# A change to a kernel

A Trainium2 kernel in Tile for eight cores. Each change is traced through the code before it is run; then its result is given, and at the end why.

## The inputs

From the reference program:

~~~python
kernel_name = 'mk_xattn_ffn_d1_seqx_r8_8a40aa'
~~~

The reference program's inputs, by name, type and shape, before any split over the cores:

~~~text
x: bfloat16 [4, 256, 128]
ctx_768: bfloat16 [4, 256, 96]
L0_xattn_q_w: bfloat16 [128, 128]
L0_xattn_q_b: bfloat16 [128]
L0_xattn_kv_w: bfloat16 [96, 256]
L0_xattn_kv_b: bfloat16 [256]
L0_xattn_proj_w: bfloat16 [128, 128]
L0_xattn_proj_b: bfloat16 [128]
L0_ffn_ln1_w: bfloat16 [128]
L0_ffn_ln2_w: bfloat16 [128]
L0_ffn_Wq: bfloat16 [128, 128]
L0_ffn_bq: bfloat16 [128]
L0_ffn_Wk: bfloat16 [128, 32]
L0_ffn_bk: bfloat16 [32]
L0_ffn_Wv: bfloat16 [128, 32]
L0_ffn_bv: bfloat16 [32]
L0_ffn_qn_w: bfloat16 [8]
L0_ffn_kn_w: bfloat16 [8]
L0_ffn_Wg: bfloat16 [8, 8]
L0_ffn_bg: bfloat16 [8]
L0_ffn_Wo: bfloat16 [128, 128]
L0_ffn_bo: bfloat16 [128]
L0_ffn_Wr: bfloat16 [128, 8]
L0_ffn_br: bfloat16 [8]
L0_ffn_W1: bfloat16 [8, 128, 512]
L0_ffn_b1: bfloat16 [8, 512]
L0_ffn_W2: bfloat16 [8, 256, 128]
L0_ffn_b2: bfloat16 [8, 128]
~~~

## The kernel

This version passes the check below. Lines that stand in the diff are not repeated here, as marked.

~~~python
# ... lines 1 to 4 stand in the diff
F32 = mybir.dt.float32
BF = mybir.dt.bfloat16
HF = mybir.dt.float16
U32 = mybir.dt.uint32
AF = mybir.ActivationFunctionType
OP = mybir.AluOpType
AX = mybir.AxisListType
NEG = -1.0e30
SC = 8.0 ** -0.5
def input_shard_spec():
    ab = ("core_a", "core_b")
    return {"x": (ab, "hbm", None), "ctx_768": (ab, None, None)}
def _core_table():
    inv = 1.0 / 10000.0 ** (np.arange(0, 8, 2, dtype=np.float32) / 8)
    t = np.arange(256, dtype=np.float32)
    f = t[:, None] * inv[None, :].astype(np.float32)
    c, s = np.cos(f), np.sin(f)
    tab = np.zeros((8, 128, 20), np.float32)
    for r in range(8):
        h = r % 2
        cc, ss = c[h * 128:(h + 1) * 128], s[h * 128:(h + 1) * 128]
        tab[r, :, 0:4] = cc
# ... lines 27 to 310 stand in the diff
        nc.vector.tensor_copy(oT2[:], p_oT2[:])
        p_wg = PS([128, 9], F32, "p_wg")
        nc.tensor.matmul(p_wg[:], e8[:], wg[:], start=True, stop=True)
        wgb = T([128, 16, 8], HF, "wgb")
        nc.vector.tensor_tensor(wgb[:], blk.rearrange("p (h d) -> p h d", d=8), p_wg[:, 0:8].unsqueeze(1).to_broadcast([128, 16, 8]), OP.mult)
        bgh = T([128, 1], F32, "bgh")
        nc.vector.tensor_scalar(bgh[:], p_wg[:, 8:9], 0.5, None, OP.mult)
        wof = T([128, 128], BF, "wof")
        nc.gpsimd.tensor_scalar(wof[:], wo[:], 0.5, None, OP.mult)
        p_g = PS([128, 128], F32, "p_g")
        nc.tensor.matmul(p_g[:], wgb[:].rearrange("p h d -> p (h d)"), oT2[:], start=True, stop=True)
        th = T([128, 128], F32, "th")
        nc.scalar.activation(th[:], p_g[:], AF.Tanh, scale=0.5, bias=bgh[:])
# ... lines 324 to 347 stand in the diff
        nc.vector.scalar_tensor_tensor(lg[:], p_lg[:], r3[:], brB[:], OP.mult, OP.add)
        mx = T([128, 8], F32, "mx")
        nc.vector.max(mx[:], lg[:])
        ix = T([128, 8], U32, "ix")
# ... lines 352 to 379 stand in the diff
            nc.tensor.matmul(p_u[:], hm[:, e, :], w1[:, e, :], start=False, stop=(e == 7))
        t2 = T([128, 256], F32, "t2")
        nc.scalar.activation(t2[:], p_u[:, 256:512], AF.Tanh, scale=0.5)
        act = T([128, 256], BF, "act")
        nc.vector.scalar_tensor_tensor(act[:], t2[:], 1.0, p_u[:, 0:256], OP.add, OP.mult)
        am = T([128, 2, 8, 128], BF, "am")
# ... lines 386 to 398 stand in the diff
        res = T([128, 128], BF, "res")
        nc.vector.tensor_tensor(res[:], p_y[:], xs[:], OP.add)
        fin = T([128, 8, 128], BF, "fin")
        with tc.collective(replica_groups=[list(range(8))], shared_outs=[fin[:]], sems=1) as cc:
            (recv,) = cc.sems
            inc = cc.remote_dma_broadcast_einops(fin[:], res[:], remote_sem=recv, repeat="R p f -> S p R f")
            cc.wait_inc(recv, inc, acquire=[fin[:]])
        nc.sync.dma_start(out=out[:, :, :].rearrange("b (h p) c -> p (b h) c", p=128), in_=fin[:])
~~~

## The check

Each version is built for the chip and then run in the instruction-level simulator with its race detector on. The run must end, and the outputs must be finite and agree with the reference within bounds. A version can fail by a data race, a semaphore race, a deadlock, NaN or inf, wrong values, a read of memory that it has not written, or a refusal by the build. The simulator fills memory that was never written with NaN and refuses most reads of bytes that still belong to an earlier tile. Tile gives a tile its slot at its first write; tiles of one tag take their slots in the order in which the code first writes them, while other ready work may be reordered; a deadlock over slots is found when the kernel is built.

## Change 1, to the kernel above

~~~diff
--- before.py
+++ after.py
@@ -1,4 +1,3 @@
-import math
 import numpy as np
 import concourse.bass as bass
 from concourse import mybir
@@ -27,284 +26,305 @@
         tab[r, :, 4:8] = cc
         tab[r, :, 8:12] = -ss
         tab[r, :, 12:16] = ss
-        tab[r, :, 16] = 0.0 if h else NEG
+        tab[r, :, 16] = float(h)
     return tab.reshape(8 * 128, 20)
-def _const_pack():
+def _small_pack():
     p = np.arange(128)
-    ident = np.eye(128, dtype=np.float32)
+    jm = ((p[:, None] // 8) % 4 == np.arange(4)[None, :]).astype(np.float32)
+    iota = np.tile(np.arange(8, dtype=np.float32), (128, 1))
+    return np.concatenate([jm, iota], axis=1)
+def _big_pack():
+    p = np.arange(128)
     causal = np.where(p[:, None] <= p[None, :], 0.0, NEG).astype(np.float32)
     block = (p[:, None] // 8 == p[None, :] // 8).astype(np.float32)
     e8 = np.zeros((128, 128), np.float32)
     e8[:8] = (np.arange(8)[:, None] == p[None, :] % 8)
-    jm = np.zeros((128, 128), np.float32)
-    jm[:4] = ((p[None, :] // 8) % 4 == np.arange(4)[:, None])
-    iota = np.tile(np.arange(8, dtype=np.float32), (128, 1))
-    delta = np.zeros((128, 512), np.float32)
-    for j in range(4):
-        delta[j, j * 128:(j + 1) * 128] = 1.0
-    return np.concatenate([ident, causal, block, e8, jm, delta, iota], axis=1)
+    return np.concatenate([causal, block, e8], axis=1)
 def kernel(tc, ins, outs):
     nc = tc.nc
     out = outs[0]
     W = lambda k: ins["L0_xattn_" + k]
     G = lambda k: ins["L0_ffn_" + k]
     row = lambda ap: ap[:].unsqueeze(0)
-    pack_np = _const_pack()
-    pack_d = nc.inline_tensor(pack_np, name="cpack")
+    col = lambda ap: ap[:].unsqueeze(1)
+    small_d = nc.inline_tensor(_small_pack(), name="csmall")
+    big_d = nc.inline_tensor(_big_pack(), name="cbig")
     core_d = nc.inline_tensor(_core_table(), name="ctab")
     with tc.sbuf_pool(name="sb", bufs=1) as sb, tc.psum_pool(name="ps", bufs=1) as ps:
         def T(shape, dt, name):
             return sb.tile(shape, dt, name=name)
         def PS(shape, dt, name, tag="mm", bufs=3):
             return ps.tile(shape, dt, name=name, tag=tag, bufs=bufs)
-        pid = nc.sync.partition_id()
+        def PSS(name):
+            return ps.tile([128, 2, 512], F32, name=name, tag="S", bufs=2)
+        nc.scalar.preload_act_table_set("natural_log_exp_and_others")
         x_sb = T([128, 128], BF, "x_sb")
         nc.sync.dma_start(out=x_sb[:], in_=ins["x"][:, :, :].rearrange("b n c -> (b n) c"))
         ctx_sb = T([128, 2, 96], BF, "ctx_sb")
-        nc.sync.dma_start(out=ctx_sb[:], in_=ins["ctx_768"][:, :, :].rearrange("b (k p) c -> p (b k) c", p=128))
-        cp = T([128, pack_np.shape[1]], F32, "cp")
-        nc.sync.dma_start(out=cp[:], in_=pack_d[:, :])
-        wq = T([128, 128], BF, "wq")
-        nc.sync.dma_start(out=wq[:], in_=W("q_w")[:, :])
+        nc.scalar.dma_start(out=ctx_sb[:], in_=ins["ctx_768"][:, :, :].rearrange("b (k p) c -> p (b k) c", p=128))
         wkv = T([97, 256], BF, "wkv")
         nc.sync.dma_start(out=wkv[0:96, :], in_=W("kv_w")[:, :])
-        nc.sync.dma_start(out=wkv[96:97, :], in_=row(W("kv_b")))
-        qb4 = T([4, 128], BF, "qb4")
-        nc.sync.dma_start(out=qb4[:], in_=row(W("q_b")).to_broadcast([4, 128]))
+        nc.scalar.dma_start(out=wkv[96:97, :], in_=row(W("kv_b")))
+        cs = T([128, 12], F32, "cs")
+        nc.sync.dma_start(out=cs[:], in_=small_d[:, :])
+        wq = T([128, 128], BF, "wq")
+        nc.scalar.dma_start(out=wq[:], in_=W("q_w")[:, :])
+        qbc = T([128, 1], BF, "qbc")
+        nc.sync.dma_start(out=qbc[:], in_=col(W("q_b")))
+        rows = T([1, 512], BF, "rows")
+        nc.sync.dma_start(out=rows[:, 0:128], in_=row(W("proj_b")))
         wp = T([128, 128], BF, "wp")
         nc.sync.dma_start(out=wp[:], in_=W("proj_w")[:, :])
-        rows = T([1, 512], BF, "rows")
-        nc.sync.dma_start(out=rows[:, 0:128], in_=row(W("proj_b")))
-        nc.sync.dma_start(out=rows[:, 128:256], in_=row(G("ln1_w")))
-        nc.sync.dma_start(out=rows[:, 256:384], in_=row(G("bo")))
-        core = T([128, 20], F32, "core")
-        nc.sync.dma_start(out=core[:], in_=core_d[bass.ds(pid * 128, 128), :])
-        wqkv = T([128, 352], BF, "wqkv")
+        wqkv = T([128, 192], BF, "wqkv")
         nc.sync.dma_start(out=wqkv[:, 0:128], in_=G("Wq")[:, :])
         nc.sync.dma_start(out=wqkv[:, 128:160], in_=G("Wk")[:, :])
         nc.sync.dma_start(out=wqkv[:, 160:192], in_=G("Wv")[:, :])
-        bqkv = T([1, 352], BF, "bqkv")
+        ln1c = T([128, 1], BF, "ln1c")
+        nc.sync.dma_start(out=ln1c[:], in_=col(G("ln1_w")))
+        bqkv = T([1, 192], BF, "bqkv")
         nc.sync.dma_start(out=bqkv[:, 0:128], in_=row(G("bq")))
         nc.sync.dma_start(out=bqkv[:, 128:160], in_=row(G("bk")))
         nc.sync.dma_start(out=bqkv[:, 160:192], in_=row(G("bv")))
         qkn = T([128, 2, 8], BF, "qkn")
         nc.sync.dma_start(out=qkn[:, 0, :], in_=row(G("qn_w")).to_broadcast([128, 8]))
         nc.sync.dma_start(out=qkn[:, 1, :], in_=row(G("kn_w")).to_broadcast([128, 8]))
+        pid = nc.sync.partition_id()
+        core = T([128, 20], F32, "core")
+        nc.sync.dma_start(out=core[:], in_=core_d[bass.ds(pid * 128, 128), :])
+        cb = T([128, 384], F32, "cb")
+        nc.sync.dma_start(out=cb[:], in_=big_d[:, :])
         wg = T([8, 9], BF, "wg")
         nc.sync.dma_start(out=wg[:, 0:8], in_=G("Wg")[:, :])
-        nc.sync.dma_start(out=wg[:, 8:9], in_=G("bg")[:].unsqueeze(1))
+        nc.sync.dma_start(out=wg[:, 8:9], in_=col(G("bg")))
         wo = T([128, 128], BF, "wo")
         nc.sync.dma_start(out=wo[:], in_=G("Wo")[:, :])
-        ln2r = T([128, 128], BF, "ln2r")
-        nc.sync.dma_start(out=ln2r[:], in_=row(G("ln2_w")).to_broadcast([128, 128]))
+        nc.sync.dma_start(out=rows[:, 128:256], in_=row(G("bo")))
         ln2c = T([128, 1], BF, "ln2c")
-        nc.sync.dma_start(out=ln2c[:], in_=G("ln2_w")[:].unsqueeze(1))
+        nc.sync.dma_start(out=ln2c[:], in_=col(G("ln2_w")))
         wr = T([128, 8], BF, "wr")
         nc.sync.dma_start(out=wr[:], in_=G("Wr")[:, :])
         brB = T([128, 8], BF, "brB")
         nc.sync.dma_start(out=brB[:], in_=row(G("br")).to_broadcast([128, 8]))
+        w1 = T([128, 8, 512], BF, "w1")
+        nc.sync.dma_start(out=w1[:], in_=G("W1")[:, :, :].rearrange("e d f -> d e f"))
+        w2 = T([128, 2, 8, 128], BF, "w2")
+        for k in range(2):
+            nc.sync.dma_start(out=w2[:, k, :, :], in_=G("W2")[:, k * 128:(k + 1) * 128, :].rearrange("e f d -> f e d"))
         b1 = T([8, 512], BF, "b1")
         nc.sync.dma_start(out=b1[:], in_=G("b1")[:, :])
         b2 = T([8, 128], BF, "b2")
         nc.sync.dma_start(out=b2[:], in_=G("b2")[:, :])
-        w1 = T([128, 8, 512], BF, "w1")
-        nc.sync.dma_start(out=w1[:], in_=G("W1")[:, :, :].rearrange("e d f -> d e f"))
-        w2 = T([128, 2, 8, 128], BF, "w2")
-        for k in range(2):
-            nc.sync.dma_start(out=w2[:, k, :, :], in_=G("W2")[:, k * 128:(k + 1) * 128, :].rearrange("e f d -> f e d"))
-        idf = cp[:, 0:128]
-        blk = cp[:, 256:384]
-        iota8 = cp[:, 1024:1032]
         idb = T([128, 128], BF, "idb")
-        nc.vector.tensor_copy(idb[:], idf)
         idh = T([128, 128], HF, "idh")
-        nc.gpsimd.tensor_copy(idh[:], idf)
-        half = T([128, 20], F32, "half")
-        nc.gpsimd.memset(half[:], -0.5)
-        wqm = T([128, 4, 4, 4, 8], BF, "wqm")
-        nc.gpsimd.memset(wqm[:], 0.0)
-        wq_v = wq[:].rearrange("c (g j d) -> c g j d", g=4, j=4)
-        for j in range(4):
-            nc.gpsimd.tensor_copy(wqm[:, j, :, j, :], wq_v[:, :, j, :])
-        qbm = T([4, 128], BF, "qbm")
-        nc.gpsimd.tensor_tensor(qbm[:], qb4[:], cp[0:4, 512:640], OP.mult)
-        delta = T([4, 512], BF, "delta")
-        d0 = 640
-        nc.gpsimd.tensor_copy(delta[:], cp[0:4, d0:d0 + 512])
-        iota8 = cp[:, d0 + 512:d0 + 520]
-        caus = T([128, 128], BF, "caus")
-        nc.gpsimd.tensor_copy(caus[:], cp[:, 128:256])
-        e8 = T([8, 128], BF, "e8")
-        nc.gpsimd.tensor_copy(e8[:], cp[0:8, 384:512])
+        idf = T([128, 128], F32, "idf")
+        cen = T([128, 128], F32, "cen")
         ones = T([1, 128], BF, "ones")
+        onef = T([128, 128], BF, "onef")
+        nc.gpsimd.memset(onef[:], 1.0)
+        nc.gpsimd.affine_select(idb[:], onef[:], pattern=[[-1, 128]], compare_op=OP.is_equal, fill=0.0, base=0, channel_multiplier=1)
         nc.gpsimd.memset(ones[:], 1.0)
-        onesc = T([128, 128], BF, "onesc")
-        nc.gpsimd.memset(onesc[:], 1.0)
+        nc.gpsimd.tensor_copy(idh[:], idb[:])
         ctxT = T([97, 256], BF, "ctxT")
         nc.gpsimd.memset(ctxT[96:97, :], 1.0)
+        vA = T([128, 2, 16, 9], HF, "vA")
+        nc.gpsimd.memset(vA[:], 1.0)
+        half = T([128, 1], F32, "half")
+        nc.gpsimd.memset(half[:], -0.5)
+        vB = T([128, 2, 4, 9], HF, "vB")
+        nc.gpsimd.memset(vB[:], 1.0)
+        nc.gpsimd.tensor_copy(idf[:], idb[:])
+        nc.gpsimd.tensor_scalar(cen[:], idf[:], 1.0 / 128, None, OP.subtract)
+        jm = cs[:, 0:4]
+        iota8 = cs[:, 4:12]
         p_ct = PS([96, 256], BF, "p_ct")
         for k in range(2):
             nc.tensor.transpose(p_ct[:, k * 128:(k + 1) * 128], ctx_sb[:, k, :], idb[:])
-        nc.vector.tensor_copy(ctxT[0:96, :], p_ct[:])
+        nc.scalar.copy(ctxT[0:96, :], p_ct[:])
         p_k = PS([128, 256], F32, "p_k")
         nc.tensor.matmul(p_k[:], wkv[:, 0:128], ctxT[:], start=True, stop=True)
         kT = T([128, 256], HF, "kT")
         nc.scalar.copy(kT[:], p_k[:])
-        vA = T([128, 2, 16, 9], HF, "vA")
-        nc.gpsimd.memset(vA[:], 1.0)
+        kM = T([128, 4, 256], HF, "kM")
+        for j in range(4):
+            eng = nc.vector if j < 2 else nc.gpsimd
+            eng.tensor_scalar(kM[:, j, :], kT[:], jm[:, j:j + 1], None, OP.mult)
         p_v = PS([128, 2, 128], F32, "p_v")
         for k in range(2):
             nc.tensor.matmul(p_v[:, k, :], ctxT[:, k * 128:(k + 1) * 128], wkv[:, 128:256], start=True, stop=True)
-            nc.vector.tensor_copy(vA[:, k, :, 0:8], p_v[:, k, :].rearrange("p (h d) -> p h d", d=8))
-        def ln_stats(src, name):
-            st = T([128, 6], F32, name + "_st")
-            nc.vector.bn_stats(st[:], src)
-            mv = T([128, 2], F32, name + "_mv")
-            nc.vector.bn_aggr(mv[:], st[:])
-            return mv
-        def rpow(src, name, mul, add):
-            n = src.shape[1]
+        nc.vector.tensor_copy(vA[:, :, :, 0:8], p_v[:].rearrange("p k (h d) -> p k h d", d=8))
+        def rsq(src, n, name, scale, eps):
             a = T([128, n], F32, name + "_a")
-            nc.vector.tensor_scalar(a[:], src, mul, add, OP.mult, OP.add)
+            nc.scalar.activation(a[:], src, AF.Ln, scale=scale, bias=eps)
             r = T([128, n], F32, name + "_r")
-            nc.gpsimd.tensor_tensor(r[:], a[:], half[:, 0:n], OP.pow)
+            nc.scalar.activation(r[:], a[:], AF.Exp, scale=-0.5)
             return r
-        mv0 = ln_stats(x_sb[:], "ln0")
-        r0 = rpow(mv0[:, 1:2], "r0", 1.0, 1e-5)
+        epsc = T([128, 4], F32, "epsc")
+        nc.gpsimd.memset(epsc[:, 0:1], 1e-5)
+        nc.gpsimd.memset(epsc[:, 1:2], 1e-11)
+        nc.gpsimd.memset(epsc[:, 2:3], 1e-6)
+        st0 = T([128, 6], F32, "st0")
+        nc.vector.bn_stats(st0[:], x_sb[:])
+        mv0 = T([128, 2], F32, "mv0")
+        nc.vector.bn_aggr(mv0[:], st0[:])
+        r0 = rsq(mv0[:, 1:2], 1, "r0", 1.0, epsc[:, 0:1])
         xl = T([128, 128], HF, "xl")
         nc.vector.tensor_scalar(xl[:], x_sb[:], mv0[:, 0:1], r0[:], OP.subtract, OP.mult)
         p_xT = PS([128, 128], HF, "p_xT")
         nc.tensor.transpose(p_xT[:], xl[:], idh[:])
         xlT = T([128, 128], HF, "xlT")
         nc.vector.tensor_copy(xlT[:], p_xT[:])
-        p_q = PS([128, 4, 128], F32, "p_q")
-        nc.tensor.matmul(p_q[:], qbm[:], delta[:].rearrange("k (j n) -> k j n", j=4), start=True, stop=False)
-        for j in range(4):
-            nc.tensor.matmul(p_q[:, j, :], wqm[:, j].rearrange("c g j d -> c (g j d)"), xlT[:], start=False, stop=(j == 3))
-        qT = T([128, 4, 128], HF, "qT")
-        nc.vector.tensor_copy(qT[:, 0:2, :], p_q[:, 0:2, :])
-        nc.scalar.copy(qT[:, 2:4, :], p_q[:, 2:4, :])
+        p_q = PS([128, 128], F32, "p_q")
+        nc.tensor.matmul(p_q[:], wq[:], xlT[:], start=True, stop=True)
+        qT = T([128, 128], HF, "qT")
+        qbf = T([128, 1], F32, "qbf")
+        nc.gpsimd.tensor_copy(qbf[:], qbc[:])
+        nc.vector.tensor_scalar(qT[:], p_q[:], qbf[:], None, OP.add)
         P1 = T([128, 2, 16, 128], BF, "P1")
         p_o = PS([128, 16, 9], F32, "p_o", tag="o", bufs=1)
-        for g in range(4):
+        rl = T([128, 16], F32, "rl")
+        o1 = T([128, 16, 8], HF, "o1")
+        def pv(po, P, V, heads, vidx):
+            for h in heads:
+                for k in range(2):
+                    nc.tensor.matmul(po[:, h, :], P[:, k, h, :], V[:, k, vidx(h), :], start=(k == 0), stop=(k == 1))
+        def norm_heads(po, r, o, a, b):
+            nc.vector.reciprocal(r[:, a:b], po[:, a:b, 8])
+            nc.vector.tensor_tensor(o[:, a:b, :], po[:, a:b, 0:8], r[:, a:b].unsqueeze(2).to_broadcast([128, b - a, 8]), OP.mult)
+        for gp in range(2):
             for k in range(2):
-                p_s = PS([128, 4, 128], F32, f"s{g}{k}", tag="S", bufs=4)
-                nc.tensor.matmul(p_s[:], kT[32 * g:32 * g + 32, k * 128:(k + 1) * 128], qT[32 * g:32 * g + 32], start=True, stop=True)
-                nc.scalar.activation(P1[:, k, 4 * g:4 * g + 4, :], p_s[:], AF.Exp, scale=SC)
-        for h in range(16):
-            for k in range(2):
-                nc.tensor.matmul(p_o[:, h, :], P1[:, k, h, :], vA[:, k, h, :], start=(k == 0), stop=(k == 1))
-                rl = T([128, 16], F32, "rl")
-        nc.vector.reciprocal(rl[:], p_o[:, :, 8])
-        o1 = T([128, 16, 8], HF, "o1")
-        nc.vector.tensor_tensor(o1[:], p_o[:, :, 0:8], rl[:].unsqueeze(2).to_broadcast([128, 16, 8]), OP.mult)
+                p_s = PSS(f"s{gp}{k}")
+                for j in range(4):
+                    for gg in range(2):
+                        g = 2 * gp + gg
+                        sl = slice(32 * g, 32 * g + 32)
+                        nc.tensor.matmul(p_s[:, gg, j * 128:(j + 1) * 128], kM[sl, j, k * 128:(k + 1) * 128], qT[sl, :], start=True, stop=True)
+                nc.scalar.activation(P1[:, k, 8 * gp:8 * gp + 8, :].rearrange("p h n -> p (h n)"), p_s[:].rearrange("p a f -> p (a f)"), AF.Exp, scale=SC)
+            pv(p_o, P1, vA, range(8 * gp, 8 * gp + 8), lambda h: h)
+        norm_heads(p_o, rl, o1, 0, 16)
+        wl = T([128, 192], F32, "wl")
+        ln1f = T([128, 1], F32, "ln1f")
+        nc.gpsimd.tensor_copy(ln1f[:], ln1c[:])
+        nc.gpsimd.tensor_scalar(wl[:], wqkv[:], ln1f[:], None, OP.mult)
+        p_wc = PS([128, 192], F32, "p_wc")
+        nc.tensor.matmul(p_wc[:], cen[:], wl[:], start=True, stop=True)
+        wc = T([128, 192], HF, "wc")
+        nc.vector.tensor_copy(wc[:], p_wc[:])
+        p_bb = PS([128, 192], F32, "p_bb")
+        nc.tensor.matmul(p_bb[:], ones[:], bqkv[:], start=True, stop=True)
+        bB = T([128, 192], F32, "bB")
+        nc.vector.tensor_copy(bB[:], p_bb[:])
+        qkf = T([128, 2, 8], F32, "qkf")
+        nc.gpsimd.tensor_scalar(qkf[:, 0, :], qkn[:, 0, :], SC, None, OP.mult)
+        nc.gpsimd.tensor_copy(qkf[:, 1, :], qkn[:, 1, :])
+        rope = T([128, 2, 20, 8], HF, "rope")
+        for t in range(2):
+            tb = core[:, 8 * t:8 * t + 8].unsqueeze(1)
+            nc.gpsimd.tensor_tensor(rope[:, t, 0:16, :], tb.to_broadcast([128, 16, 8]), qkf[:, 0:1, :].to_broadcast([128, 16, 8]), OP.mult)
+            nc.gpsimd.tensor_tensor(rope[:, t, 16:20, :], tb.to_broadcast([128, 4, 8]), qkf[:, 1:2, :].to_broadcast([128, 4, 8]), OP.mult)
+        caus = T([128, 128], BF, "caus")
+        nc.gpsimd.tensor_copy(caus[:], cb[:, 0:128])
+        blk = cb[:, 128:256]
+        e8 = T([8, 128], BF, "e8")
+        nc.gpsimd.tensor_copy(e8[:], cb[0:8, 256:384])
         p_oT = PS([128, 128], HF, "p_oT")
         nc.tensor.transpose(p_oT[:], o1[:].rearrange("p h d -> p (h d)"), idh[:])
         oT = T([128, 128], HF, "oT")
         nc.vector.tensor_copy(oT[:], p_oT[:])
         p_x1 = PS([128, 128], F32, "p_x1")
         nc.tensor.matmul(p_x1[:], ones[:], rows[:, 0:128], start=True, stop=False)
+        nc.tensor.matmul(p_x1[:], idb[:], x_sb[:], start=False, stop=False)
         nc.tensor.matmul(p_x1[:], oT[:], wp[:], start=False, stop=True)
-        x1 = T([128, 128], F32, "x1")
-        nc.vector.tensor_tensor(x1[:], p_x1[:], x_sb[:], OP.add)
-        mv1 = ln_stats(x1[:], "ln1")
-        r1 = rpow(mv1[:, 1:2], "r1", 1.0, 1e-5)
-        r2 = rpow(mv1[:, 1:2], "r2", 1.0 + 1e-6, 1e-11)
-        hh = T([128, 128], HF, "hh")
-        nc.vector.tensor_scalar(hh[:], x1[:], mv1[:, 0:1], r2[:], OP.subtract, OP.mult)
-        z = T([128, 128], F32, "z")
-        nc.vector.tensor_scalar(z[:], x1[:], mv1[:, 0:1], r1[:], OP.subtract, OP.mult)
-        p_l1 = PS([128, 1], F32, "p_l1")
-        nc.tensor.matmul(p_l1[:], rows[:, 128:256], ones[:, 0:1], start=True, stop=True)
-        ln1c = T([128, 1], F32, "ln1c")
-        nc.vector.tensor_copy(ln1c[:], p_l1[:])
-        p_hT = PS([128, 128], HF, "p_hT")
-        nc.tensor.transpose(p_hT[:], hh[:], idh[:])
-        hT = T([128, 128], HF, "hT")
-        nc.vector.tensor_scalar(hT[:], p_hT[:], ln1c[:], None, OP.mult)
-        sw_o = wqkv[:, 192:352].rearrange("c (h t d) -> c h t d", t=2, d=4)
-        sw_i = wqkv[:, 0:160].rearrange("c (h t d) -> c h t d", t=2, d=4)
-        bs_o = bqkv[:, 192:352].rearrange("c (h t d) -> c h t d", t=2, d=4)
-        bs_i = bqkv[:, 0:160].rearrange("c (h t d) -> c h t d", t=2, d=4)
-        for t in range(2):
-            nc.gpsimd.tensor_copy(sw_o[:, :, t, :], sw_i[:, :, 1 - t, :])
-            nc.gpsimd.tensor_copy(bs_o[:, :, t, :], bs_i[:, :, 1 - t, :])
-        qkf = T([128, 2, 8], F32, "qkf")
-        nc.gpsimd.tensor_copy(qkf[:], qkn[:])
-        rope = T([128, 2, 20, 8], F32, "rope")
-        for t in range(2):
-            tb = core[:, 8 * t:8 * t + 8].unsqueeze(1)
-            nc.gpsimd.tensor_tensor(rope[:, t, 0:16, :], tb.to_broadcast([128, 16, 8]), qkf[:, 0:1, :].to_broadcast([128, 16, 8]), OP.mult)
-            nc.gpsimd.tensor_tensor(rope[:, t, 16:20, :], tb.to_broadcast([128, 4, 8]), qkf[:, 1:2, :].to_broadcast([128, 4, 8]), OP.mult)
-        p_qkv = PS([128, 352], F32, "p_qkv")
-        nc.tensor.matmul(p_qkv[:], ones[:], bqkv[:], start=True, stop=False)
-        nc.tensor.matmul(p_qkv[:], hT[:], wqkv[:], start=False, stop=True)
+        p_x1T = PS([128, 128], F32, "p_x1T")
+        nc.tensor.matmul(p_x1T[:], rows[:, 0:128], ones[:], start=True, stop=False)
+        nc.tensor.matmul(p_x1T[:], x_sb[:], idb[:], start=False, stop=False)
+        nc.tensor.matmul(p_x1T[:], wp[:], oT[:], start=False, stop=True)
+        x1T = T([128, 128], HF, "x1T")
+        nc.scalar.copy(x1T[:], p_x1T[:])
+        st1 = T([128, 6], F32, "st1")
+        nc.vector.bn_stats(st1[:], p_x1[:])
+        mv1 = T([128, 2], F32, "mv1")
+        nc.vector.bn_aggr(mv1[:], st1[:])
+        r2 = rsq(mv1[:, 1:2], 1, "r2", 1.0 + 1e-6, epsc[:, 1:2])
+        p_qkv = PS([128, 192], F32, "p_qkv")
+        nc.tensor.matmul(p_qkv[:], x1T[:], wc[:], start=True, stop=True)
+        qs = T([128, 160], HF, "qs")
+        nc.vector.scalar_tensor_tensor(qs[:], p_qkv[:, 0:160], r2[:], bB[:, 0:160], OP.mult, OP.add)
+        send = T([128, 164], HF, "send")
         sq = T([128, 160], F32, "sq")
-        nc.scalar.activation(sq[:], p_qkv[:, 0:160], AF.Square)
-        m1 = T([128, 160], F32, "m1")
-        nc.vector.tensor_tensor(m1[:], p_qkv[:, 0:160], rope[:, 0].rearrange("p h d -> p (h d)"), OP.mult)
-        m2 = T([128, 160], F32, "m2")
-        nc.vector.tensor_tensor(m2[:], p_qkv[:, 192:352], rope[:, 1].rearrange("p h d -> p (h d)"), OP.mult)
+        nc.scalar.activation(sq[:], qs[:], AF.Square)
+        m1 = T([128, 20, 8], HF, "m1")
+        m2 = T([128, 20, 8], HF, "m2")
+        m3 = T([128, 20, 8], HF, "m3")
+        qsv = qs[:].rearrange("p (h d) -> p h d", d=8)
+        nc.vector.tensor_tensor(m1[:], qsv, rope[:, 0], OP.mult)
+        nc.vector.tensor_tensor(m2[:, :, 0:4], qsv[:, :, 4:8], rope[:, 1, :, 0:4], OP.mult)
+        nc.vector.tensor_tensor(m2[:, :, 4:8], qsv[:, :, 0:4], rope[:, 1, :, 4:8], OP.mult)
         ssq = T([128, 20], F32, "ssq")
         nc.vector.tensor_reduce(ssq[:], sq[:].rearrange("p (h d) -> p h d", d=8), AX.X, OP.add)
-        rn = rpow(ssq[:], "rn", 0.125, 1e-6)
-        m3 = T([128, 160], F32, "m3")
+        rn = rsq(ssq[:], 20, "rn", 0.125, epsc[:, 2:3])
         nc.vector.tensor_tensor(m3[:], m1[:], m2[:], OP.add)
-        qh = T([128, 16, 8], HF, "qh")
         kh = T([128, 4, 4, 8], HF, "kh")
-        m3v = m3[:].rearrange("p (h d) -> p h d", d=8)
-        for j in range(4):
-            nc.vector.tensor_tensor(kh[:, :, j, :], m3v[:, 16:20], rn[:, 16:20].unsqueeze(2).to_broadcast([128, 4, 8]), OP.mult)
-        nc.vector.tensor_tensor(qh[:], m3v[:, 0:16], rn[:, 0:16].unsqueeze(2).to_broadcast([128, 16, 8]), OP.mult)
-        send = T([128, 160], HF, "send")
-        nc.scalar.copy(send[:, 128:160], p_qkv[:, 160:192])
+        nc.vector.tensor_copy(kh[:], m3[:, 16:20].unsqueeze(2).to_broadcast([128, 4, 4, 8]))
         p_kT = PS([128, 128], HF, "p_kT")
         nc.tensor.transpose(p_kT[:], kh[:].rearrange("p g j d -> p (g j d)"), idh[:])
-        nc.scalar.copy(send[:, 0:128], p_kT[:])
-        every = T([128, 8, 160], HF, "every")
+        nc.vector.scalar_tensor_tensor(send[:, 128:160], p_qkv[:, 160:192], r2[:], bB[:, 160:192], OP.mult, OP.add)
+        nc.gpsimd.tensor_copy(send[:, 160:164], rn[:, 16:20])
+        nc.vector.tensor_copy(send[:, 0:128], p_kT[:])
+        qh = T([128, 16, 8], HF, "qh")
+        nc.vector.tensor_tensor(qh[:], m3[:, 0:16], rn[:, 0:16].unsqueeze(2).to_broadcast([128, 16, 8]), OP.mult)
+        p_qT = PS([128, 128], HF, "p_qT")
+        nc.tensor.transpose(p_qT[:], qh[:].rearrange("p h d -> p (h d)"), idh[:])
+        q2T = T([128, 128], HF, "q2T")
+        nc.vector.tensor_copy(q2T[:], p_qT[:])
+        kO = T([128, 2, 4, 128], HF, "kO")
+        for j in range(4):
+            eng = nc.vector if j < 2 else nc.gpsimd
+            eng.tensor_scalar(kO[:, 0, j, :], send[:, 0:128], jm[:, j:j + 1], None, OP.mult)
+        every = T([128, 8, 164], HF, "every")
         with tc.collective(replica_groups=[list(range(8))], shared_outs=[every[:]], sems=1) as cc:
             (recv,) = cc.sems
             inc = cc.remote_dma_broadcast_einops(every[:], send[:], remote_sem=recv, repeat="R p f -> S p R f")
             cc.wait_inc(recv, inc, acquire=[every[:]])
         pidv = nc.vector.partition_id()
-        oth = T([128, 160], HF, "oth")
+        oth = T([128, 164], HF, "oth")
         nc.vector.tensor_copy(oth[:], every[:, bass.ds((pidv // 2) * 2, 1), :].rearrange("p o f -> p (o f)"))
-        p_qT = PS([128, 128], HF, "p_qT")
-        nc.tensor.transpose(p_qT[:], qh[:].rearrange("p h d -> p (h d)"), idh[:])
-        q2T = T([128, 4, 128], HF, "q2T")
-        jm = T([128, 4], F32, "jm")
-        p_jm = PS([128, 4], F32, "p_jm")
-        nc.tensor.matmul(p_jm[:], cp[0:4, 512:640], cp[0:4, 0:4], start=True, stop=True)
-        nc.vector.tensor_copy(jm[:], p_jm[:])
         for j in range(4):
-            if j % 2 == 0:
-                nc.vector.tensor_scalar(q2T[:, j, :], p_qT[:], jm[:, j:j + 1], None, OP.mult)
-            else:
-                nc.scalar.activation(q2T[:, j, :], p_qT[:], AF.Copy, scale=jm[:, j:j + 1])
-        vB = T([128, 2, 4, 9], HF, "vB")
-        nc.gpsimd.memset(vB[:], 1.0)
+            nc.vector.tensor_scalar(kO[:, 1, j, :], oth[:, 0:128], jm[:, j:j + 1], None, OP.mult)
         nc.gpsimd.tensor_copy(vB[:, 0, :, 0:8], send[:, 128:160].rearrange("p (g d) -> p g d", d=8))
         nc.gpsimd.tensor_copy(vB[:, 1, :, 0:8], oth[:, 128:160].rearrange("p (g d) -> p g d", d=8))
+        vF = T([128, 4, 9], HF, "vF")
+        nc.gpsimd.tensor_scalar(vF[:], vB[:, 1], core[:, 16:17], None, OP.mult)
+        rko = T([128, 4], F32, "rko")
+        nc.gpsimd.tensor_copy(rko[:], oth[:, 160:164])
+        r1 = rsq(mv1[:, 1:2], 1, "r1", 1.0, epsc[:, 0:1])
+        z = T([128, 128], F32, "z")
+        nc.vector.tensor_scalar(z[:], p_x1[:], mv1[:, 0:1], r1[:], OP.subtract, OP.mult)
+        x1 = T([128, 128], F32, "x1")
+        nc.vector.tensor_copy(x1[:], p_x1[:])
         P2 = T([128, 2, 16, 128], BF, "P2")
-        for k in range(2):
-            src = send if k == 0 else oth
-            for g in range(4):
-                p_s = PS([128, 4, 128], F32, f"t{g}{k}", tag="S", bufs=4)
+        p_o2 = PS([128, 16, 9], F32, "p_o2", tag="o", bufs=1)
+        for k in range(2):
+            rk = (rn[:, 16:20] if k == 0 else rko[:])
+            for gp in range(2):
+                p_s = PSS(f"t{gp}{k}")
                 if k == 0:
-                    nc.tensor.matmul(p_s[:], idb[:], caus[:].unsqueeze(1).to_broadcast([128, 4, 128]), start=True, stop=False)
-                nc.tensor.matmul(p_s[:], src[32 * g:32 * g + 32, 0:128], q2T[32 * g:32 * g + 32], start=(k == 1), stop=True)
-                if k == 0:
-                    nc.scalar.activation(P2[:, k, 4 * g:4 * g + 4, :], p_s[:], AF.Exp, scale=SC)
-                else:
-                    nc.scalar.activation(P2[:, k, 4 * g:4 * g + 4, :], p_s[:], AF.Exp, scale=SC, bias=core[:, 16:17])
-        p_o2 = PS([128, 16, 9], F32, "p_o2", tag="o", bufs=1)
+                    for gg in range(2):
+                        nc.tensor.matmul(p_s[:, gg, :].rearrange("p (j n) -> p j n", j=4), idb[:], caus[:].unsqueeze(1).to_broadcast([128, 4, 128]), start=True, stop=False)
+                for j in range(4):
+                    for gg in range(2):
+                        g = 2 * gp + gg
+                        sl = slice(32 * g, 32 * g + 32)
+                        nc.tensor.matmul(p_s[:, gg, j * 128:(j + 1) * 128], kO[sl, k, j, :], q2T[sl, :], start=(k == 1), stop=(k == 1 or j == 3))
+                for gg in range(2):
+                    g = 2 * gp + gg
+                    nc.scalar.activation(P2[:, k, 4 * g:4 * g + 4, :].rearrange("p h n -> p (h n)"), p_s[:, gg, :], AF.Exp, scale=rk[:, g:g + 1])
         for h in range(16):
-            for k in range(2):
-                nc.tensor.matmul(p_o2[:, h, :], P2[:, k, h, :], vB[:, k, h // 4, :], start=(k == 0), stop=(k == 1))
+            nc.tensor.matmul(p_o2[:, h, :], P2[:, 0, h, :], vB[:, 0, h // 4, :], start=True, stop=False)
+            nc.tensor.matmul(p_o2[:, h, :], P2[:, 1, h, :], vF[:, h // 4, :], start=False, stop=True)
+        nc.scalar.preload_act_table_set("exp_and_others")
         rl2 = T([128, 16], F32, "rl2")
-        nc.vector.reciprocal(rl2[:], p_o2[:, :, 8])
         o2 = T([128, 16, 8], HF, "o2")
-        nc.vector.tensor_tensor(o2[:], p_o2[:, :, 0:8], rl2[:].unsqueeze(2).to_broadcast([128, 16, 8]), OP.mult)
+        norm_heads(p_o2, rl2, o2, 0, 16)
         p_oT2 = PS([128, 128], HF, "p_oT2")
         nc.tensor.transpose(p_oT2[:], o2[:].rearrange("p h d -> p (h d)"), idh[:])
         oT2 = T([128, 128], HF, "oT2")
@@ -324,24 +344,29 @@
         og = T([128, 128], HF, "og")
         nc.vector.scalar_tensor_tensor(og[:], th[:], 1.0, oT2[:], OP.add, OP.mult)
         p_x2 = PS([128, 128], F32, "p_x2")
-        nc.tensor.matmul(p_x2[:], ones[:], rows[:, 256:384], start=True, stop=False)
+        nc.tensor.matmul(p_x2[:], ones[:], rows[:, 128:256], start=True, stop=False)
         nc.tensor.matmul(p_x2[:], og[:], wof[:], start=False, stop=True)
         x2 = T([128, 128], F32, "x2")
         nc.vector.tensor_tensor(x2[:], p_x2[:], z[:], OP.add)
+        x2h = T([128, 128], HF, "x2h")
+        nc.gpsimd.tensor_copy(x2h[:], x2[:])
         xs = T([128, 128], F32, "xs")
         nc.gpsimd.tensor_tensor(xs[:], x2[:], x1[:], OP.add)
         wrf = T([128, 8], F32, "wrf")
-        nc.gpsimd.tensor_tensor(wrf[:], wr[:], ln2c[:].to_broadcast([128, 8]), OP.mult)
+        ln2f = T([128, 1], F32, "ln2f")
+        nc.gpsimd.tensor_copy(ln2f[:], ln2c[:])
+        nc.gpsimd.tensor_scalar(wrf[:], wr[:], ln2f[:], None, OP.mult)
+        p_xT2 = PS([128, 128], F32, "p_xT2")
+        nc.tensor.transpose(p_xT2[:], x2[:], idf[:])
         junk = T([128, 128], F32, "junk")
         ss2 = T([128, 1], F32, "ss2")
         nc.scalar.activation(junk[:], x2[:], AF.Square, accum_out=ss2[:])
-        r3 = rpow(ss2[:], "r3", 1.0 / 128, 1e-6)
-        h2 = T([128, 128], BF, "h2")
-        nc.vector.scalar_tensor_tensor(h2[:], x2[:], r3[:], ln2r[:], OP.mult, OP.mult)
-        p_xT2 = PS([128, 128], F32, "p_xT2")
-        nc.tensor.transpose(p_xT2[:], x2[:], idf)
         x2T = T([128, 128], F32, "x2T")
+        r3a = T([128, 1], F32, "r3a")
+        nc.vector.tensor_scalar(r3a[:], ss2[:], 1.0 / 128, 1e-6, OP.mult, OP.add)
         nc.vector.tensor_copy(x2T[:], p_xT2[:])
+        r3 = T([128, 1], F32, "r3")
+        nc.gpsimd.tensor_tensor(r3[:], r3a[:], half[:], OP.pow)
         p_lg = PS([128, 8], F32, "p_lg")
         nc.tensor.matmul(p_lg[:], x2T[:], wrf[:], start=True, stop=True)
         lg = T([128, 8], F32, "lg")
@@ -352,28 +377,37 @@
         nc.vector.max_index(ix[:], mx[:], lg[:])
         ixf = T([128, 1], F32, "ixf")
         nc.vector.tensor_copy(ixf[:], ix[:, 0:1])
+        ohr = T([128, 8], F32, "ohr")
+        nc.vector.tensor_scalar(ohr[:], iota8, ixf[:], r3[:], OP.is_equal, OP.mult)
         oh = T([128, 8], F32, "oh")
-        nc.vector.tensor_scalar(oh[:], iota8, ixf[:], None, OP.is_equal)
+        nc.gpsimd.tensor_scalar(oh[:], iota8, ixf[:], None, OP.is_equal)
         ohb = T([128, 8], BF, "ohb")
         nc.gpsimd.tensor_copy(ohb[:], oh[:])
-        D = T([128, 8, 128], BF, "D")
-        for e in range(8):
-            if e % 2 == 0:
-                nc.vector.tensor_scalar(D[:, e, :], idb[:], oh[:, e:e + 1], None, OP.mult)
-            else:
-                nc.scalar.activation(D[:, e, :], idb[:], AF.Copy, scale=oh[:, e:e + 1])
+        def diag(dst, s, engs):
+            for e in range(8):
+                if engs[e] == "v":
+                    nc.vector.tensor_scalar(dst[:, e, :], idh[:], s[:, e:e + 1], None, OP.mult)
+                elif engs[e] == "p":
+                    nc.gpsimd.tensor_scalar(dst[:, e, :], idh[:], s[:, e:e + 1], None, OP.mult)
+                else:
+                    nc.scalar.activation(dst[:, e, :], idh[:], AF.Copy, scale=s[:, e:e + 1])
+        Dr = T([128, 8, 128], HF, "Dr")
+        diag(Dr, ohr, "vvvavvaa")
+        D = T([128, 8, 128], HF, "D")
+        diag(D, oh, "pppppppp")
         p_ot = PS([8, 128], F32, "p_ot")
         nc.tensor.matmul(p_ot[:], ohb[:], idb[:], start=True, stop=True)
         ohT = T([8, 128], BF, "ohT")
         nc.scalar.copy(ohT[:], p_ot[:])
-        hm = T([128, 8, 128], BF, "hm")
+        hm = T([128, 8, 128], HF, "hm")
+        p_h = PSS("p_h")
         for a in range(2):
-            p_h = PS([128, 4, 128], F32, f"p_h{a}", tag="S", bufs=4)
-            nc.tensor.matmul(p_h[:], h2[:], D[:, 4 * a:4 * a + 4, :], start=True, stop=True)
+            nc.tensor.matmul(p_h[:, a, :], x2h[:], Dr[:, 4 * a:4 * a + 4, :], start=True, stop=True)
+            dst = hm[:, 4 * a:4 * a + 4, :].rearrange("p e n -> p (e n)")
             if a == 0:
-                nc.vector.tensor_copy(hm[:, 0:4, :], p_h[:])
+                nc.vector.tensor_scalar(dst, p_h[:, a, :], ln2f[:], None, OP.mult)
             else:
-                nc.scalar.copy(hm[:, 4:8, :], p_h[:])
+                nc.scalar.activation(dst, p_h[:, a, :], AF.Copy, scale=ln2f[:])
         p_u = PS([128, 512], F32, "p_u")
         nc.tensor.matmul(p_u[:], ohT[:], b1[:], start=True, stop=False)
         for e in range(8):
@@ -386,13 +420,14 @@
         p_y = PS([128, 128], F32, "p_y")
         nc.tensor.matmul(p_y[:], ohT[:], b2[:], start=True, stop=False)
         for k in range(2):
+            p_a = PSS(f"p_a{k}")
             for a in range(2):
-                p_a = PS([128, 4, 128], F32, f"p_a{k}{a}", tag="S", bufs=4)
-                nc.tensor.matmul(p_a[:], act[:, k * 128:(k + 1) * 128], D[:, 4 * a:4 * a + 4, :], start=True, stop=True)
+                nc.tensor.matmul(p_a[:, a, :], act[:, k * 128:(k + 1) * 128], D[:, 4 * a:4 * a + 4, :], start=True, stop=True)
+                dst = am[:, k, 4 * a:4 * a + 4, :].rearrange("p e n -> p (e n)")
                 if a == 0:
-                    nc.vector.tensor_scalar(am[:, k, 0:4, :], p_a[:], 0.5, None, OP.mult)
+                    nc.vector.tensor_scalar(dst, p_a[:, a, :], 0.5, None, OP.mult)
                 else:
-                    nc.scalar.activation(am[:, k, 4:8, :], p_a[:], AF.Copy, scale=0.5)
+                    nc.scalar.activation(dst, p_a[:, a, :], AF.Copy, scale=0.5)
         for k in range(2):
             for e in range(8):
                 nc.tensor.matmul(p_y[:], am[:, k, e, :], w2[:, k, e, :], start=False, stop=(k == 1 and e == 7))
~~~

### Trace

1. Hunks in order.
 - Header and tables: `import math` goes; table column 16 becomes `float(h)`; the pack splits into small (`jm`, `iota`) and big (`causal`, `block`, `e8`).
 - Loads: some DMAs move to `nc.scalar`; new `cs`, `qbc`, `ln1c`, `cb`; `wqkv` and `bqkv` shrink to 192 columns; `bo` moves to `rows[:, 128:256]`.
 - Constants: the identity comes from `affine_select`; `cen` and `epsc` are new.
 - Cross attention: masked `kM`, unmasked `qT`; tag `S` becomes two tiles of `[128, 2, 512]` F32.
 - Self attention: `wc` folds LN1; `p_x1T` replaces a transpose; `rsq` uses Ln and Exp; `send` grows to 164 columns; the mask becomes `vF`.
 - FFN: `Dr`, `D`, `hm` become HF; `p_h` and `p_a` become two-bank tiles.

2. PSUM space. Tag `mm` has 3 one-bank slots (largest tile `p_u`, 512 F32, 2 KiB). Tag `S` has 2 slots of 2 × 2048 bytes, 4 banks. Tag `o` has 1. The sum is 3 + 4 + 1 = 8 banks, exactly the eight in the Trainium skill's PSUM page. Closed.

3. Can the `mm` slots lock? First writes run `p_ct, p_k, p_v, p_xT, p_q, p_wc, p_bb, p_oT, p_x1, p_x1T, p_qkv, p_kT, p_qT`. `p_x1` lives until `nc.vector.tensor_copy(x1[:], p_x1[:])`, written after the collective. At `p_kT`, `p_x1` and perhaps `p_qkv` are held, while `p_x1T` is freed by `nc.scalar.copy(x1T[:], p_x1T[:])`, which must precede `p_qkv`'s matmul. So a slot is free.
 If slots rotated strictly, `p_kT` (index 11, slot 2) would wait on `p_x1` (index 8, slot 2). Its last readers are `z` and `x1`, which need only `mv1`, `r1` and `p_x1`, none derived from `p_kT` or the collective. They are ready work and can go first. No data cycle exists.

4. Tags `S` and `o`. `s00, s01, s10, s11` alternate over two slots; each is released by its Exp. `pv` for gp=0 needs P1 heads 0–7, both k, already issued. `p_o2` follows `p_o`, last read by `norm_heads(p_o, rl, o1, 0, 16)`. Nothing circular.

5. Row tiles in one bank. For gp=0, j=0 the matmuls use rows 0–31 into bank half gg=0 and rows 32–63 into gg=1; at gp=1, j=3, rows 64–95 and 96–127 likewise. The Trainium skill's PSUM page says different row tiles may not write one bank at once. Each half is 512 F32 = 2 KiB, so each of the two row tiles has its own bank; reuse by another g waits for the Exp. Closed by `p_s[:, gg, j * 128:(j + 1) * 128]`.

6. Accumulate bits. In cross attention each 128-column matmul has `start=True, stop=True`; a later start clears bits of the bank but not data, and no column is added to afterwards. In self attention k=0 the `caus` matmul starts all 512 columns, then j=0..3 add with `start=False`; j=3 stops. For k=1 each is a lone start. `p_o2` head h is start with `P2[:, 0]`, then add with `P2[:, 1]`, before h+1 starts. Correct.

7. Cross attention numbers. `jm` is `(p // 8) % 4 == j`. Within partitions 32g..32g+31 it leaves head 4g+j. Output order (gg, j) is head 8gp + 4gg + j, matching `P1[:, k, 8 * gp:8 * gp + 8, :]`. The q bias, formerly a masked matmul, is now a per-channel add from `qbf`, F32, written before use. Same scores.

8. Identity. `base=0, channel_multiplier=1, pattern=[[-1, 128]]` gives p − i; equality keeps the one and other places get 0. `idh`, `idf`, `cen` derive from it. `cen` is I − 1/128, symmetric, so `wc` is centring times `ln1_w` times the weights.

9. LN1 and x1T. `rows.T @ ones` gives b[c]; `x_sb.T @ idb` gives x[n,c]; `wp.T @ oT` gives the projection transposed. The result is x1 transposed. `x1T.T @ wc` is (x1 − mean) weighted; `qs` multiplies by `r2` and adds `bB`. `r2` is exp(−0.5·ln((1+1e-6)var + 1e-11)), the old power. `epsc` columns 0, 1 and 2 are each set; column 3 is never read.

10. Rope. `m2` halves: columns 0:4 take `qsv[4:8]` by −sin, 4:8 take `qsv[0:4]` by +sin, as the old swapped columns did. `qkf[:, 0]` carries SC, so the q side holds scale and `rn`. The key side is left unnormalised and the Exp takes `scale=rk[:, g:g + 1]`; score partitions are keys, so a per-partition scale is right. Masked scores are about −1e30·rk, finite in F32 for ordinary rk, and Exp gives 0.

11. Exchange. `send` columns 0:128, 128:160 and 160:164 are all written before the broadcast; `every` is `[128, 8, 164]`. `oth` is the even core's slice. `vF` multiplies values and the ones column by h, so an even core gets zero numerator and denominator from that half. Normalised q and k bound the scores, so the unmasked Exp stays finite: no inf times zero.

12. Engine legality. GpSimd touches `kT, send, oth, x2, wqkv, idh`, all SBUF. VectorE `qs` has one PSUM tensor, `p_qkv`, plus SBUF `bB`. `cen` with `wl` is F32 with F32; other pairs are 16-bit. PSUM writes other than transposes are F32. `rn` is reduced in F32.

13. FFN. `Dr` is the one-hot times `r3`; `x2h.T @ Dr` is x2·r3 per expert, then times `ln2f` by channel. The old `h2` is reproduced. `D` stays unscaled. Is `matmul(p_h[:, a, :], x2h[:], Dr[:, 4 * a:4 * a + 4, :])`, output `[128, 512]` against moving `[128, 4, 128]`, accepted? Counts agree, 512 each, in the same order, one bank. Whether the builder wants equal ranks the Trainium skill does not say; no printed line refuses it.

14. ACT tables. Ln and Exp share `natural_log_exp_and_others`; Tanh is in `exp_and_others`. The Trainium skill's ScalarE page says a back-end pass places needed loads, so a moved preload costs time. Names removed (`half` wide, `ln2r`, `onesc`, `cp`) have no remaining use in printed lines; `blk`, `e8`, `iota8`, `idf` are redefined before use.

15. Weighing. No certain fault was found. The riskiest new access is the long-lived `p_x1`, read after the collective; its independent readers and the freed `p_x1T` slot close it. The remaining doubts are the rank difference in step 13 and routing precision with fp16. The forecast is a pass.

Verdict before the run: it passes the check (chance of passing: 72 in 100).

### Result

The version passed the check.

## Why change 1 passed

A near version produced NaN or inf:

~~~text
concourse.bass_interp.WorkerFailure: Worker process crashed during simulation: 1 (exit code 1), 2 (exit code 1)
Worker 1 raised bass_rust.NonfiniteError: send_347 has 22 nan elements, 0.10230654761904763%
(The other workers' errors are in this exception's `raised`, and on stderr.)
~~~

From that version to this one:

~~~diff
--- before.py
+++ after.py
@@ -250,5 +250,5 @@
         qs = T([128, 160], HF, "qs")
         nc.vector.scalar_tensor_tensor(qs[:], p_qkv[:, 0:160], r2[:], bB[:, 0:160], OP.mult, OP.add)
-        send = T([128, 168], HF, "send")
+        send = T([128, 164], HF, "send")
         sq = T([128, 160], F32, "sq")
         nc.scalar.activation(sq[:], qs[:], AF.Square)
@@ -269,5 +269,5 @@
         nc.tensor.transpose(p_kT[:], kh[:].rearrange("p g j d -> p (g j d)"), idh[:])
         nc.vector.scalar_tensor_tensor(send[:, 128:160], p_qkv[:, 160:192], r2[:], bB[:, 160:192], OP.mult, OP.add)
-        nc.gpsimd.tensor_copy(send[:, 160:168].bitcast(F32), rn[:, 16:20])
+        nc.gpsimd.tensor_copy(send[:, 160:164], rn[:, 16:20])
         nc.vector.tensor_copy(send[:, 0:128], p_kT[:])
         qh = T([128, 16, 8], HF, "qh")
@@ -281,5 +281,5 @@
             eng = nc.vector if j < 2 else nc.gpsimd
             eng.tensor_scalar(kO[:, 0, j, :], send[:, 0:128], jm[:, j:j + 1], None, OP.mult)
-        every = T([128, 8, 168], HF, "every")
+        every = T([128, 8, 164], HF, "every")
         with tc.collective(replica_groups=[list(range(8))], shared_outs=[every[:]], sems=1) as cc:
             (recv,) = cc.sems
@@ -287,5 +287,5 @@
             cc.wait_inc(recv, inc, acquire=[every[:]])
         pidv = nc.vector.partition_id()
-        oth = T([128, 168], HF, "oth")
+        oth = T([128, 164], HF, "oth")
         nc.vector.tensor_copy(oth[:], every[:, bass.ds((pidv // 2) * 2, 1), :].rearrange("p o f -> p (o f)"))
         for j in range(4):
@@ -295,4 +295,6 @@
         vF = T([128, 4, 9], HF, "vF")
         nc.gpsimd.tensor_scalar(vF[:], vB[:, 1], core[:, 16:17], None, OP.mult)
+        rko = T([128, 4], F32, "rko")
+        nc.gpsimd.tensor_copy(rko[:], oth[:, 160:164])
         r1 = rsq(mv1[:, 1:2], 1, "r1", 1.0, epsc[:, 0:1])
         z = T([128, 128], F32, "z")
@@ -303,5 +305,5 @@
         p_o2 = PS([128, 16, 9], F32, "p_o2", tag="o", bufs=1)
         for k in range(2):
-            rk = (rn[:, 16:20] if k == 0 else oth[:, 160:168].bitcast(F32))
+            rk = (rn[:, 16:20] if k == 0 else rko[:])
             for gp in range(2):
                 p_s = PSS(f"t{gp}{k}")
~~~

The weak place is the four key norms that ride in the fp16 tile `send`. This version writes them with `nc.gpsimd.tensor_copy(send[:, 160:164], rn[:, 16:20])`, which converts each F32 value to one fp16 number. The receiver widens them with `nc.gpsimd.tensor_copy(rko[:], oth[:, 160:164])`, and the Exp of the k=1 half takes `rko` as its scale.

The near version put raw F32 words there through `send[:, 160:168].bitcast(F32)`. Read as HF, each word is two numbers, and a half whose five exponent bits are all ones with a nonzero mantissa is NaN. The message fits: 22 of 21504 elements is 0.1023 percent, and 21504 is 128 × 168, the whole near `send`. The low halves number 128 × 4 = 512; with roughly random bits about 1 in 32, or 16, would be NaN, so 22 is likely from them.

The rule is that most operands an instruction or a DMA reads are tested for finiteness in the dtype of the view through which they are read; the broadcast reads `send[:]` with no bitcast, so as HF. The message does not name the instruction that tripped it.

On the chip the outcome is unclear (not run): the near version also passes these halves through an HF-to-HF Vector copy into `oth`. The Trainium skill says streams are converted to fp32 outside raw-bit mode; whether NaN payloads survive that it does not say.

The trace in hindsight. Steps 10 and 11 come nearest to the weak place: key norms as a per-partition Exp scale, and every `send` column written before the broadcast. Neither asked how F32 `rn` is held in an HF tile, nor mentioned `rko`, so the place where the near version broke was not examined.

Step 12 is false in "other pairs are 16-bit": `p_lg` multiplies F32 `x2T` by F32 `wrf`, and `p_xT2` transposes F32 `x2` with F32 `idf`.

The pass settles, for the build and simulator, step 13's rank doubt, 512 columns against `[128, 4, 128]`, and step 15's fp16 routing doubt on the test's inputs. Step 3 rests partly on scheduler freedom to reorder; the build found no deadlock.

To carry over. When F32 values are packed into a 16-bit tile that is sent to other cores, check whether they are converted or bitcast: raw F32 halves can read as NaN when the tile is read through a view in its 16-bit float dtype, as with no bitcast.
